# A change to a kernel

A Trainium2 kernel in raw Bass. Each change is traced through the code before it is run; then its result is given, and at the end why.

## The inputs

From the reference program:

~~~python
kernel_name = 'mk_seq_preln_d1_jaxref_r8_70b7c2'
~~~

The reference program's inputs, by name, type and shape:

~~~text
L0_attn_x: float32 [2, 1024, 256]
L0_attn_w_in: float32 [1024, 256]
L0_attn_w_out: float32 [256, 512]
L0_attn_conv_w: float32 [512, 1, 4]
L0_attn_conv_b: float32 [512]
L0_attn_D: float32 [512]
L0_ffn_wq: float32 [256, 2048]
L0_ffn_bq: float32 [2048]
L0_ffn_wk: float32 [256, 2048]
L0_ffn_bk: float32 [2048]
L0_ffn_wv: float32 [256, 2048]
L0_ffn_bv: float32 [2048]
L0_ffn_wo: float32 [2048, 256]
L0_ffn_bo: float32 [256]
L0_ffn_ln1_w: float32 [256]
L0_ffn_ln1_b: float32 [256]
L0_ffn_ln2_w: float32 [256]
L0_ffn_ln2_b: float32 [256]
L0_ffn_w_gate: float32 [256, 4]
L0_ffn_we1: float32 [4, 256, 256]
L0_ffn_be1: float32 [4, 256]
L0_ffn_we2: float32 [4, 256, 256]
L0_ffn_be2: float32 [4, 256]
~~~

## The kernel

This version passes the check below. Parts that the changes do not touch are left out, as marked.

~~~python
from contextlib import ExitStack
import concourse.bass as bass
from concourse import mybir
F32 = mybir.dt.float32
F32R = mybir.dt.float32r
BF16 = mybir.dt.bfloat16
ALU = mybir.AluOpType
ACT = mybir.ActivationFunctionType
AX = mybir.AxisListType
P = 128
BATCH, SEQ, D = 2, 1024, 256
TOK = BATCH * SEQ
DC = D // P
DI = 512
IB = DI // P
TAPS = 4
HEADS, HD = 16, 128
EXPERTS, EI = 4, 256
IC = EI // P
HALF = SEQ // 2
TG = HALF // P
GROUPS = TOK // HALF
QB = SEQ // P
SCALE = float(HD) ** -0.5
EPS = 1e-5
BIG = -1e30
WQK = 4 * P + 2
WOV = D + 1
def scores_width(i):
    return max(256, (i + 1) * P)
def score_banks(i):
    return 1 if scores_width(i) <= 512 else 2
def spread(buf, i):
    nb = score_banks(i)
    return buf[:, 0:nb, 0:scores_width(i) // nb]
def packed(buf, i):
    return buf[:, 0:scores_width(i)].rearrange("p (a n) -> p a n", a=score_banks(i))
CHUNKS = [(i, j, min(4, i + 1 - j)) for i in range(QB) for j in range(0, i + 1, 4)]
NCH = len(CHUNKS)
FIRST_CHUNK = [min(c for c in range(NCH) if CHUNKS[c][0] == i) for i in range(QB)]
LAST_CHUNK = [max(c for c in range(NCH) if CHUNKS[c][0] == i) for i in range(QB)]
CHUNKS_TO_HALF = [LAST_CHUNK[3] + 1, NCH]
PE_STEPS = [
    [("S", 0), ("V", 0)],
    [("S", 1), ("V", 1)],
    [("S", 2)],
    [("S", 3), ("Q", 0)],
    [("T", 0), ("S", 4), ("Q", 1)],
    [("T", 1)],
    [("T", 2), ("S", 5)],
    [("T", 3), ("Q", 2)],
    [("T", 4), ("S", 6)],
    [("O", 0), ("T", 5)],
    [("S", 7), ("W", 0), ("W", 1)],
    [("T", 6)],
    [("Q", 3)],
    [("T", 7)],
    [("O", 1)],
    [("W", 2), ("W", 3)],
]
FOLLOW = {
    "S": [("max", 0), ("exp", 0), ("recip", 1), ("norm", 1)],
    "V": [("v_hi", 0), ("v_lo", 0)],
    "Q": [("q_cos", 0), ("q_swap", 0), ("q_sin", 0), ("q_rope", 1), ("q_hi", 2), ("q_lo", 2)],
# ... lines 65 to 68 left out
MISC = [(op, k) for step in PE_STEPS for op, k in step if op in "VQOW"]
def unit_order():
    order, later = [], [[] for _ in range(len(PE_STEPS) + 4)]
    for n, step in enumerate(PE_STEPS):
        for op, k in step:
            parts = [("C", c) for c in range(FIRST_CHUNK[k], LAST_CHUNK[k] + 1)] if op == "T" else [(op, k)]
            for part, a in parts:
                order.append((part, a))
                for what, lag in FOLLOW[part]:
                    if lag:
                        later[n + lag].append((what, a))
                    else:
                        order.append((what, a))
        order += later[n]
    return order + [x for rest in later[len(PE_STEPS):] for x in rest]
UNIT = unit_order()
def wait(eng, sem, value):
    if not isinstance(value, int) or value > 0:
        eng.wait_ge(sem, value)
def conv_layer(nc, x, w_in_t, w_out_t, conv_par, ln1, ident_d, x2_d, h0_d, h1h, h1l, h1f):
    with ExitStack() as ctx:
        def sb(name, shape, dt=F32):
            return ctx.enter_context(nc.sbuf_tensor(name, shape, dt))
        def pb(name, shape, dt=F32):
            return ctx.enter_context(nc.psum_tensor(name, shape, dt))
        def sem(name):
            return ctx.enter_context(nc.semaphore("a_" + name))
        ident = sb("a_ident", [P, P])
# ... lines 97 to 102 left out
        woh = sb("woh", [P, IB, D], F32R)
        wol = sb("wol", [P, IB, D], F32R)
# ... lines 105 to 122 left out
        ps_t = pb("a_ps_t", [P, DC, HALF])
# ... lines 124 to 136 left out
        norm_done = sem("norm_done")
# ... lines 138 to 307 left out
def attention(nc, w_qk, w_v, w_ov, rope, ident_d, identb_d, mask_d, h1h, h1l, h1f, acc):
    with ExitStack() as ctx:
        def sb(name, shape, dt=F32):
            return ctx.enter_context(nc.sbuf_tensor(name, shape, dt))
        def pb(name, shape, dt=F32):
            return ctx.enter_context(nc.psum_tensor(name, shape, dt))
        def sem(name):
            return ctx.enter_context(nc.semaphore("b_" + name))
        ident = sb("b_ident", [P, P])
        identb = sb("b_identb", [P, P], BF16)
        mask = sb("b_mask", [P, 2 * P], BF16)
# ... lines 319 to 323 left out
        wv = sb("b_wv", [P, DC, P])
        wov = sb("b_wov", [P, WOV])
        woh = sb("b_woh", [P, D], F32R)
        wol = sb("b_wol", [P, D], F32R)
        bv = sb("b_bv", [P, 1])
        qkh = [sb(f"b_qkh{b}", [P, 2, SEQ], F32R) for b in range(BATCH)]
        qkl = [sb(f"b_qkl{b}", [P, 2, SEQ], F32R) for b in range(BATCH)]
        rot = sb("b_rot", [P, 2, HALF])
        swp = sb("b_swp", [P, 2, HALF])
        vh = sb("b_vh", [P, QB, HD], F32R)
        vl = sb("b_vl", [P, QB, HD], F32R)
        prob = [sb(f"b_prob{i}", [P, SEQ]) for i in range(4)]
        pth = [sb(f"b_pth{f}", [P, 4 * f + 4, HALF], F32R) for f in range(2)]
        ptl = [sb(f"b_ptl{f}", [P, 4 * f + 4, HALF], F32R) for f in range(2)]
        oh = [sb(f"b_oh{f}", [P, HALF], F32R) for f in range(2)]
        ol = [sb(f"b_ol{f}", [P, HALF], F32R) for f in range(2)]
        nmax = sb("b_nmax", [P, BATCH, QB])
        rsum = sb("b_rsum", [P, BATCH, QB])
        rinv = sb("b_rinv", [P, BATCH, QB])
        ps_s = [pb(f"b_ps_s{i}", [P, 2, HALF]) for i in range(2)]
        ps_t = pb("b_ps_t", [P, 2, HALF])
        ps_m = pb("b_ps_m", [P, 2, HALF])
        const_loaded = sem("const_loaded")
        qk_loaded = sem("qk_loaded")
        v_loaded = sem("v_loaded")
        ov_loaded = sem("ov_loaded")
        zeroed = sem("zeroed")
        wqk_hi, wqk_lo = sem("wqk_hi"), sem("wqk_lo")
        wo_hi, wo_lo = sem("wo_hi"), sem("wo_lo")
        s_done, max_done, exp_done = sem("s_done"), sem("max_done"), sem("exp_done")
        recip_done, norm_done = sem("recip_done"), sem("norm_done")
        t_done, p_hi, p_lo = sem("t_done"), sem("p_hi"), sem("p_lo")
        q_done, q_cos, q_swap, q_sin = sem("q_done"), sem("q_cos"), sem("q_swap"), sem("q_sin")
        q_rope, q_hi, q_lo = sem("q_rope"), sem("q_hi"), sem("q_lo")
        v_done, v_hi, v_lo = sem("v_done"), sem("v_hi"), sem("v_lo")
        o_done, o_hi, o_lo = sem("o_done"), sem("o_hi"), sem("o_lo")
        w_done, acc_done = sem("w_done"), sem("acc_done")
        EXP0, T0, P0, O0, W0, ACC0 = 2, NCH, 2, 2, 4, 4
        block = ctx.enter_context(nc.Block())
        @block.sync
        def _(sp):
            sp.sem_inc(exp_done, EXP0)
            sp.sem_inc(t_done, T0)
            sp.sem_inc(p_lo, P0)
            sp.sem_inc(o_done, O0)
            sp.sem_inc(w_done, W0)
            sp.sem_inc(acc_done, ACC0)
# ... lines 371 to 377 left out
            with sp.Fori(0, HEADS) as h:
# ... lines 379 to 384 left out
            sp.wait_ge(qk_loaded, 16 * (HEADS + 1))
            sp.wait_ge(ov_loaded, 16 * (HEADS + 1))
            sp.wait_ge(v_loaded, 16 * (HEADS + 1))
        def piece(k):
            return k % 2, k // 2
        @block.gpsimd
        def _(pool):
# ... lines 392 to 407 left out
            with pool.Fori(0, HEADS) as h:
                for b in range(BATCH):
                    for op, k in UNIT:
                        if op == "norm":
                            pool.wait_ge(recip_done, h * 16 + 8 * b + k + 1)
                            row = prob[k % 4][:, 0:(k + 1) * P]
                            nc.gpsimd.tensor_tensor(row, row, rinv[:, b, k:k + 1].to_broadcast([P, (k + 1) * P]),
                                                    ALU.mult).then_inc(norm_done, 1)
                        elif op == "q_sin":
                            sin(k, h * 8 + 4 * b + k + 5)
                        elif op == "q_rope":
                            rotate(k, h * 8 + 4 * b + k + 5)
        @block.scalar
        def _(act):
            def split_qk(n):
                act.wait_ge(qk_loaded, 16 * n)
# ... lines 424 to 427 left out
            def swap(k, n, free):
                which = piece(k)[0]
                act.wait_ge(q_cos, n)
                wait(act, q_rope, free)
                lo, hi = slice(0, HD // 2), slice(HD // 2, HD)
                for to, of in ((lo, hi), (hi, lo)):
                    ins = nc.scalar.activation(swp[to, k % 2, :], ps_m[of, q_bank(k), :], ACT.Identity,
# ... lines 435 to 441 left out
            q_bank = lambda k: k % 2
            split_qk(1)
            for k in range(4):
                swap(k, k + 1, k - 1)
                high(k, k + 1, qkh[0])
            q_bank = lambda k: MISC.index(("Q", k)) % 2
            with act.Fori(0, HEADS) as h:
                for b in range(BATCH):
                    if b == 0:
                        act.wait_ge(ov_loaded, h * 16 + 16)
                        act.wait_ge(w_done, h * 8 + 4)
                        nc.scalar.activation(woh[:], wov[:, 0:D], ACT.Copy).then_inc(wo_hi, 1)
                    else:
                        act.wait_ge(q_done, h * 8 + 8)
                        split_qk(h + 2)
                    for op, k in UNIT:
                        if op == "exp":
                            act.wait_ge(max_done, h * 16 + 8 * b + k + 1)
                            n = LAST_CHUNK[k - 4] + 1 + T0 if k >= 4 else LAST_CHUNK[k + 4] + 1
                            act.wait_ge(t_done, h * (2 * NCH) + NCH * b + n)
                            nc.scalar.activation(packed(prob[k % 4], k), spread(ps_s[k % 2], k), ACT.Exp,
                                                 bias=nmax[:, b, k:k + 1], accum_out=rsum[:, b, k:k + 1]).then_inc(exp_done, 1)
                        elif op == "p_hi":
                            i, j, n = CHUNKS[k]
                            f = i // 4
                            act.wait_ge(t_done, h * (2 * NCH) + NCH * b + k + 1 + T0)
                            act.wait_ge(o_done, h * 4 + 2 * b + f + 1)
                            nc.scalar.activation(pth[f][:, j:j + n, (i % 4) * P:(i % 4 + 1) * P],
                                                 ps_t[:, k % 2, 0:n * P].rearrange("p (n q) -> p n q", n=n),
                                                 ACT.Copy).then_inc(p_hi, 1)
                        elif op == "q_swap":
                            at = h * 8 + 4 * b + k + 5
                            swap(k, at, at - 2)
                        elif op == "q_hi":
                            high(k, h * 8 + 4 * b + k + 5, qkh[1 - b])
                        elif op == "v_hi":
                            act.wait_ge(v_done, h * 4 + 2 * b + k + 1)
                            act.wait_ge(o_done, h * 4 + 2 * b + 2)
                            nc.scalar.activation(vh[:, 4 * k:4 * k + 4, :],
                                                 ps_m[:, MISC.index(("V", k)) % 2, :].rearrange("p (n d) -> p n d", n=4),
                                                 ACT.Copy).then_inc(v_hi, 1)
                        elif op == "o_hi":
                            act.wait_ge(o_done, h * 4 + 2 * b + k + 1 + O0)
                            act.wait_ge(w_done, h * 8 + 4 * b + 2 * k + 2)
                            act.wait_ge(wo_lo, h + 1)
                            nc.scalar.activation(oh[k][:], ps_m[:, MISC.index(("O", k)) % 2, :], ACT.Identity,
                                                 bias=bv[:, 0:1]).then_inc(o_hi, 1)
        @block.vector
        def _(dve):
# ... lines 491 to 517 left out
            with dve.Fori(0, HEADS) as h:
                for b in range(BATCH):
                    if b == 0:
                        dve.wait_ge(wo_hi, h + 1)
                        nc.vector.tensor_tensor(wol[:], wov[:, 0:D], woh[:], ALU.subtract)
                        nc.vector.tensor_copy(bv[:], wov[:, D:D + 1]).then_inc(wo_lo, 1)
                    else:
                        dve.wait_ge(q_swap, h * 8 + 8)
                        split_qk(h + 2)
                        dve.wait_ge(wqk_lo, h + 2)
                    for op, k in UNIT:
                        if op == "max":
                            dve.wait_ge(s_done, h * 16 + 8 * b + k + 1)
                            nc.vector.tensor_reduce(nmax[:, b, k:k + 1], spread(ps_s[k % 2], k), AX.XY, ALU.max,
                                                    negate=True).then_inc(max_done, 1)
                        elif op == "recip":
                            dve.wait_ge(exp_done, h * 16 + 8 * b + k + 1 + EXP0)
                            nc.vector.reciprocal(rinv[:, b, k:k + 1], rsum[:, b, k:k + 1]).then_inc(recip_done, 1)
                        elif op == "p_lo":
                            i, j, n = CHUNKS[k]
                            f, q = i // 4, slice((i % 4) * P, (i % 4 + 1) * P)
                            dve.wait_ge(p_hi, h * (2 * NCH) + NCH * b + k + 1)
                            nc.vector.tensor_tensor(ptl[f][:, j:j + n, q],
                                                    ps_t[:, k % 2, 0:n * P].rearrange("p (n q) -> p n q", n=n),
                                                    pth[f][:, j:j + n, q], ALU.subtract).then_inc(p_lo, 1)
                        elif op == "q_cos":
                            times_cos(k, h * 8 + 4 * b + k + 5, MISC.index(("Q", k)) % 2)
                        elif op == "q_lo":
                            low(k, h * 8 + 4 * b + k + 5, qkh[1 - b], qkl[1 - b])
                        elif op == "v_lo":
                            dve.wait_ge(v_hi, h * 4 + 2 * b + k + 1)
                            nc.vector.tensor_tensor(vl[:, 4 * k:4 * k + 4, :],
                                                    ps_m[:, MISC.index(("V", k)) % 2, :].rearrange("p (n d) -> p n d", n=4),
                                                    vh[:, 4 * k:4 * k + 4, :], ALU.subtract).then_inc(v_lo, 1)
                        elif op == "o_lo":
                            dve.wait_ge(o_hi, h * 4 + 2 * b + k + 1)
                            nc.vector.scalar_tensor_tensor(out=ol[k][:], in0=ps_m[:, MISC.index(("O", k)) % 2, :],
                                                           scalar=bv[:, 0:1], in1=oh[k][:], op0=ALU.add,
                                                           op1=ALU.subtract).then_inc(o_lo, 1)
                        elif op == "acc":
                            dve.wait_ge(w_done, h * 8 + 4 * b + k + 1 + W0)
                            t = b * SEQ + (k // 2) * HALF
                            to = acc[:, k % 2, t:t + HALF]
                            nc.vector.tensor_tensor(to, ps_m[:, MISC.index(("W", k)) % 2, :], to, ALU.add).then_inc(acc_done, 1)
        @block.tensor
        def _(pe):
# ... lines 564 to 571 left out
            def bank_free(m, h, b):
                op, k = MISC[m - 2]
                if m < 2:
                    pe.wait_ge(acc_done, h * 8 + 4 * b + k + 1)
                    pe.wait_ge(q_swap, h * 8 + 4 * b + m + 3)
                elif op == "V":
                    pe.wait_ge(v_lo, h * 4 + 2 * b + k + 1)
                elif op == "Q":
                    pe.wait_ge(q_swap, h * 8 + 4 * b + k + 5)
                elif op == "O":
                    pe.wait_ge(o_lo, h * 4 + 2 * b + k + 1)
                else:
                    pe.wait_ge(acc_done, h * 8 + 4 * b + k + 1 + ACC0)
# ... lines 585 to 591 left out
            with pe.Fori(0, HEADS) as h:
                for b in range(BATCH):
                    for op, k in UNIT:
                        if (op, k) in MISC:
                            m = MISC.index((op, k))
                            bank = m % 2
                        if op == "S":
                            pe.wait_ge(q_lo, h * 8 + 4 * b + (2 if k < 4 else 4))
                            pe.wait_ge(exp_done, h * 16 + 8 * b + k + 1)
                            nb = score_banks(k)
                            w = scores_width(k) // nb
                            q = slice(k * P, (k + 1) * P)
                            for n, (l, r) in enumerate(((qkh, qkh), (qkh, qkl), (qkl, qkh))):
                                for g in range(nb):
                                    nc.tensor.matmul(ps_s[k % 2][:, g, 0:w], l[b][:, 0, q], r[b][:, 1, g * w:(g + 1) * w],
                                                     start=(n == 0), stop=(n == 2 and g < nb - 1))
                            mw = 2 * P if k == 0 else P
                            nc.tensor.matmul(ps_s[k % 2][:, nb - 1, w - mw:w], identb[:], mask[:, 0:mw],
                                             start=False, stop=True).then_inc(s_done, 1)
                        elif op == "C":
                            i, j, n = CHUNKS[k]
                            pe.wait_ge(norm_done, h * 16 + 8 * b + i + 1)
                            pe.wait_ge(p_lo, h * (2 * NCH) + NCH * b + k + 1)
                            for a in range(n):
                                ins = nc.tensor.transpose(ps_t[:, k % 2, a * P:(a + 1) * P],
                                                          prob[i % 4][:, (j + a) * P:(j + a + 1) * P], ident[:])
                            ins.then_inc(t_done, 1)
                        elif op == "V":
                            pe.wait_ge(v_loaded, h * 16 + 16)
                            bank_free(m, h, b)
                            for a in range(4):
                                t = b * SEQ + (4 * k + a) * P
                                for c in range(DC):
                                    ins = nc.tensor.matmul(ps_m[:, bank, a * HD:(a + 1) * HD], h1f[:, c, t:t + P], wv[:, c, :],
                                                           start=(c == 0), stop=(c == DC - 1))
                            ins.then_inc(v_done, 1)
                        elif op == "Q":
                            bank_free(m, h, b)
                            pe.wait_ge(wqk_lo, h + 1 + b)
                            project(k, 1 - b, bank)
                        elif op == "O":
                            bank_free(m, h, b)
                            pe.wait_ge(p_lo, h * (2 * NCH) + NCH * b + CHUNKS_TO_HALF[k] + P0)
                            pe.wait_ge(v_lo, h * 4 + 2 * b + k + 1)
                            last = 4 * k + 3
                            for j in range(last + 1):
                                q0 = min(max(0, j - 4 * k) * P, HALF - 2 * P)
                                for n, (l, r) in enumerate(((vh, pth), (vh, ptl), (vl, pth))):
                                    ins = nc.tensor.matmul(ps_m[:, bank, q0:HALF], l[:, j, :], r[k][:, j, q0:HALF],
                                                           start=(j == 0 and n == 0), stop=(j == last and n == 2))
                            ins.then_inc(o_done, 1)
                        elif op == "W":
                            bank_free(m, h, b)
                            f, d = k // 2, slice((k % 2) * P, (k % 2 + 1) * P)
                            pe.wait_ge(o_lo, h * 4 + 2 * b + f + 1)
                            pe.wait_ge(wo_lo, h + 1)
                            for n, (l, r) in enumerate(((woh, oh), (woh, ol), (wol, oh))):
                                ins = nc.tensor.matmul(ps_m[:, bank, :], l[:, d], r[f][:], start=(n == 0), stop=(n == 2))
                            ins.then_inc(w_done, 1)
def experts(nc, ln2, w_gate, w1, b1, w2, b2, bo, ident_d, x2_d, h0_d, acc, out):
    with ExitStack() as ctx:
        def sb(name, shape, dt=F32):
            return ctx.enter_context(nc.sbuf_tensor(name, shape, dt))
        def pb(name, shape, dt=F32):
            return ctx.enter_context(nc.psum_tensor(name, shape, dt))
        def sem(name):
            return ctx.enter_context(nc.semaphore("c_" + name))
        E = EXPERTS
        TILES = TOK // P
        ident = sb("c_ident", [P, P])
# ... lines 662 to 689 left out
        rest = sb("c_rest", [P, TILES, E])
# ... lines 691 to 722 left out
        HM = E * IC
        OUTS = 1 + E
# ... lines 725 to 952 left out
_CONSTS = ("ident", "identb", "mask", "rope")
def layer(nc, t, x2_d, h0_d, out):
    with ExitStack() as ctx:
        acc = ctx.enter_context(nc.sbuf_tensor("acc", [P, DC, TOK], F32))
        with ExitStack() as held:
            h1f = held.enter_context(nc.sbuf_tensor("h1f", [P, DC, TOK], F32))
            h1h = held.enter_context(nc.sbuf_tensor("h1h", [P, DC, TOK], F32R))
            h1l = held.enter_context(nc.sbuf_tensor("h1l", [P, DC, TOK], F32R))
# ... lines 961 to 963 left out
def kernel(**inputs):
# ... lines 965 to 971 left out
    def head_cols(w, h):
        return w[:, h * HD:(h + 1) * HD].reshape(DC, P, HD).transpose(1, 0, 2).reshape(P, DC * HD)
    heads = [min(h, HEADS - 1) for h in range(HEADS + 1)]
# ... lines 975 to 982 left out
    cos, sin = np.cos(angle), np.sin(angle)
    rope = np.stack([np.concatenate([cos, cos]), np.concatenate([-sin, sin])], 1).astype(np.float32)
    mask = np.where(np.arange(2 * P)[None] <= np.arange(P)[:, None], 0.0, BIG)
# ... lines 986 to 1005 left out
    for name, v in t.items():
        v = np.ascontiguousarray(v)
        arrays[name + "_dram"] = v
        aps[name] = nc.dram_tensor(name + "_dram", v.shape, mybir.dt.from_np(v.dtype), kind="ExternalInput").ap()
    x2_d = nc.dram_tensor("x2_scratch", (TOK, D), F32, kind="Internal").ap()
    h0_d = nc.dram_tensor("h0_scratch", (TOK, D), F32, kind="Internal").ap()
    out = nc.dram_tensor("out_dram", (TOK, D), F32, kind="ExternalOutput").ap()
# ... lines 1013 to 1016 left out
~~~

## The check

Each version is built for the chip and then run in the instruction-level simulator with its race detector on. The run must end, and the outputs must be finite and agree with the reference within bounds. A version can fail by a data race, a semaphore race, a deadlock, NaN or inf, wrong values, a read of memory that it has not written, or a refusal by the build. The simulator fills memory that was never written with NaN and refuses most reads of bytes that still belong to an earlier tile.

## Change 1, to the kernel above

~~~diff
--- before.py
+++ after.py
@@ -40,48 +40,74 @@
 FIRST_CHUNK = [min(c for c in range(NCH) if CHUNKS[c][0] == i) for i in range(QB)]
 LAST_CHUNK = [max(c for c in range(NCH) if CHUNKS[c][0] == i) for i in range(QB)]
 CHUNKS_TO_HALF = [LAST_CHUNK[3] + 1, NCH]
-PE_STEPS = [
-    [("S", 0), ("V", 0)],
-    [("S", 1), ("V", 1)],
-    [("S", 2)],
-    [("S", 3), ("Q", 0)],
-    [("T", 0), ("S", 4), ("Q", 1)],
-    [("T", 1)],
-    [("T", 2), ("S", 5)],
-    [("T", 3), ("Q", 2)],
-    [("T", 4), ("S", 6)],
-    [("O", 0), ("T", 5)],
-    [("S", 7), ("W", 0), ("W", 1)],
-    [("T", 6)],
-    [("Q", 3)],
-    [("T", 7)],
-    [("O", 1)],
-    [("W", 2), ("W", 3)],
+SLOT_WORK = [
+    [("S", 0, 0), ("T", 6, 1)],
+    [("Q", 0, 0)],
+    [("S", 1, 0), ("T", 7, 1)],
+    [("Q", 1, 0)],
+    [("T", 0, 0), ("S", 2, 0), ("O", 1, 1)],
+    [],
+    [("T", 1, 0), ("S", 3, 0), ("O", 2, 1)],
+    [("V", 0, 0)],
+    [("T", 2, 0), ("S", 4, 0), ("W", 2, 1), ("W", 3, 1)],
+    [("V", 1, 0), ("split_o", 0, 0)],
+    [("T", 3, 0), ("S", 5, 0), ("Q", 2, 0)],
+    [],
+    [("T", 4, 0), ("S", 6, 0), ("O", 0, 0)],
+    [("Q", 3, 0)],
+    [("T", 5, 0), ("S", 7, 0), ("W", 0, 0), ("split_qk", 0, 0)],
+    [("W", 1, 0)],
 ]
+SLOTS = len(SLOT_WORK)
 FOLLOW = {
     "S": [("max", 0), ("exp", 0), ("recip", 1), ("norm", 1)],
     "V": [("v_hi", 0), ("v_lo", 0)],
-    "Q": [("q_cos", 0), ("q_swap", 0), ("q_sin", 0), ("q_rope", 1), ("q_hi", 2), ("q_lo", 2)],
+    "Q": [("q_cos", 0), ("q_swap", 0), ("q_sin", 1), ("q_rope", 1), ("q_hi", 3), ("q_lo", 3)],
     "O": [("o_hi", 0), ("o_lo", 0)],
     "W": [("acc", 0)],
     "C": [("p_hi", 0), ("p_lo", 0)],
 }
-MISC = [(op, k) for step in PE_STEPS for op, k in step if op in "VQOW"]
+MISC = [(op, k) for slot in SLOT_WORK for op, k, _ in slot if op in "VQOW" and (op, k) != ("O", 2)]
+MISC_AGE = {(op, k): age for slot in SLOT_WORK for op, k, age in slot}
+def bank_of(op, k):
+    return MISC.index((op, k)) % 2
 def unit_order():
-    order, later = [], [[] for _ in range(len(PE_STEPS) + 4)]
-    for n, step in enumerate(PE_STEPS):
-        for op, k in step:
+    rows = [[] for _ in range(2 * SLOTS)]
+    for n, slot in enumerate(SLOT_WORK):
+        for op, k, age in slot:
             parts = [("C", c) for c in range(FIRST_CHUNK[k], LAST_CHUNK[k] + 1)] if op == "T" else [(op, k)]
             for part, a in parts:
-                order.append((part, a))
-                for what, lag in FOLLOW[part]:
-                    if lag:
-                        later[n + lag].append((what, a))
-                    else:
-                        order.append((what, a))
-        order += later[n]
-    return order + [x for rest in later[len(PE_STEPS):] for x in rest]
+                rows[n].append((part, a, age))
+                if (part, a) == ("O", 1):
+                    continue
+                for what, lag in FOLLOW.get(part, []):
+                    rows[n + lag].append((what, min(a, 1) if part == "O" else a, age))
+    late = [[(op, k, age + 1) for op, k, age in rows[SLOTS + n]] for n in range(SLOTS)]
+    return [x for n in range(SLOTS) for x in late[n] + rows[n]]
 UNIT = unit_order()
+UNITS = HEADS * BATCH
+class Unit:
+    def __init__(self, n, off):
+        self.n, self.off, self.b = n, off, off % BATCH
+    def count(self, each, k):
+        return self.n * (2 * each) + (self.off * each + k)
+    def head(self, more=0):
+        return self.n + (self.off + more) // BATCH
+def over_units(eng, work):
+    def slots(n, off):
+        for op, k, age in UNIT:
+            last = off - age == UNITS - 1 and isinstance(n, int)
+            if off < age and isinstance(n, int) or off == UNITS and not age:
+                continue
+            if last and op[0] in "Qq" or op == "split_o" and (off - age) % 2 or op == "split_qk" and (off - age) % 2:
+                continue
+            work(op, k, Unit(n, off - age))
+    slots(0, 0)
+    with eng.Fori(0, (UNITS - 2) // 2) as n:
+        slots(n, 1)
+        slots(n, 2)
+    slots(0, UNITS - 1)
+    slots(0, UNITS)
 def wait(eng, sem, value):
     if not isinstance(value, int) or value > 0:
         eng.wait_ge(sem, value)
@@ -358,16 +384,11 @@
         v_done, v_hi, v_lo = sem("v_done"), sem("v_hi"), sem("v_lo")
         o_done, o_hi, o_lo = sem("o_done"), sem("o_hi"), sem("o_lo")
         w_done, acc_done = sem("w_done"), sem("acc_done")
-        EXP0, T0, P0, O0, W0, ACC0 = 2, NCH, 2, 2, 4, 4
         block = ctx.enter_context(nc.Block())
+        def piece(k):
+            return k % 2, k // 2
         @block.sync
         def _(sp):
-            sp.sem_inc(exp_done, EXP0)
-            sp.sem_inc(t_done, T0)
-            sp.sem_inc(p_lo, P0)
-            sp.sem_inc(o_done, O0)
-            sp.sem_inc(w_done, W0)
-            sp.sem_inc(acc_done, ACC0)
             sp.dma_start(wqk[:], w_qk[0]).then_inc(qk_loaded, 16)
             sp.dma_start(cos_sin[:], rope).then_inc(const_loaded, 16)
             sp.dma_start(wv[:], w_v[0].rearrange("p (c n) -> p c n", c=DC)).then_inc(v_loaded, 16)
@@ -375,18 +396,13 @@
             sp.dma_start(ident[:], ident_d).then_inc(const_loaded, 16)
             sp.dma_start(identb[:], identb_d).then_inc(const_loaded, 16)
             sp.dma_start(mask[:], mask_d).then_inc(const_loaded, 16)
-            with sp.Fori(0, HEADS) as h:
+            with sp.Fori(0, HEADS - 1) as h:
                 sp.wait_ge(wqk_lo, h + 1)
                 sp.dma_start(wqk[:], w_qk[h + 1]).then_inc(qk_loaded, 16)
                 sp.wait_ge(wo_lo, h + 1)
                 sp.dma_start(wov[:], w_ov[h + 1]).then_inc(ov_loaded, 16)
                 sp.wait_ge(v_done, h * 4 + 4)
                 sp.dma_start(wv[:], w_v[h + 1].rearrange("p (c n) -> p c n", c=DC)).then_inc(v_loaded, 16)
-            sp.wait_ge(qk_loaded, 16 * (HEADS + 1))
-            sp.wait_ge(ov_loaded, 16 * (HEADS + 1))
-            sp.wait_ge(v_loaded, 16 * (HEADS + 1))
-        def piece(k):
-            return k % 2, k // 2
         @block.gpsimd
         def _(pool):
             nc.gpsimd.memset(acc[:], 0.0).then_inc(zeroed, 1)
@@ -405,33 +421,32 @@
             for k in range(4):
                 sin(k, k + 1)
                 rotate(k, k + 1)
-            with pool.Fori(0, HEADS) as h:
-                for b in range(BATCH):
-                    for op, k in UNIT:
-                        if op == "norm":
-                            pool.wait_ge(recip_done, h * 16 + 8 * b + k + 1)
-                            row = prob[k % 4][:, 0:(k + 1) * P]
-                            nc.gpsimd.tensor_tensor(row, row, rinv[:, b, k:k + 1].to_broadcast([P, (k + 1) * P]),
-                                                    ALU.mult).then_inc(norm_done, 1)
-                        elif op == "q_sin":
-                            sin(k, h * 8 + 4 * b + k + 5)
-                        elif op == "q_rope":
-                            rotate(k, h * 8 + 4 * b + k + 5)
+            def work(op, k, u):
+                if op == "norm":
+                    pool.wait_ge(recip_done, u.count(8, k + 1))
+                    row = prob[k % 4][:, 0:(k + 1) * P]
+                    nc.gpsimd.tensor_tensor(row, row, rinv[:, u.b, k:k + 1].to_broadcast([P, (k + 1) * P]),
+                                            ALU.mult).then_inc(norm_done, 1)
+                elif op == "q_sin":
+                    sin(k, u.count(4, k + 5))
+                elif op == "q_rope":
+                    rotate(k, u.count(4, k + 5))
+            over_units(pool, work)
         @block.scalar
         def _(act):
-            def split_qk(n):
-                act.wait_ge(qk_loaded, 16 * n)
+            def split_qk(loaded):
+                act.wait_ge(qk_loaded, loaded)
                 nc.scalar.activation(wqkh[:, 0:2, :], wqk[:, 0:2 * P].rearrange("p (c n) -> p c n", c=2), ACT.Copy,
                                      scale=SCALE)
                 nc.scalar.activation(wqkh[:, 2:4, :], wqk[:, 2 * P:4 * P].rearrange("p (c n) -> p c n", c=2),
                                      ACT.Copy).then_inc(wqk_hi, 1)
-            def swap(k, n, free):
+            def swap(k, n, bank):
                 which = piece(k)[0]
                 act.wait_ge(q_cos, n)
-                wait(act, q_rope, free)
+                wait(act, q_rope, n - 2)
                 lo, hi = slice(0, HD // 2), slice(HD // 2, HD)
                 for to, of in ((lo, hi), (hi, lo)):
-                    ins = nc.scalar.activation(swp[to, k % 2, :], ps_m[of, q_bank(k), :], ACT.Identity,
+                    ins = nc.scalar.activation(swp[to, k % 2, :], ps_m[of, bank, :], ACT.Identity,
                                                bias=bqk[of, which:which + 1])
                 ins.then_inc(q_swap, 1)
             def high(k, n, dst):
@@ -439,53 +454,45 @@
                 act.wait_ge(q_rope, n)
                 nc.scalar.activation(dst[:, which, half * HALF:(half + 1) * HALF], rot[:, k % 2, :],
                                      ACT.Copy).then_inc(q_hi, 1)
-            q_bank = lambda k: k % 2
-            split_qk(1)
+            split_qk(16)
             for k in range(4):
-                swap(k, k + 1, k - 1)
+                swap(k, k + 1, k % 2)
                 high(k, k + 1, qkh[0])
-            q_bank = lambda k: MISC.index(("Q", k)) % 2
-            with act.Fori(0, HEADS) as h:
-                for b in range(BATCH):
-                    if b == 0:
-                        act.wait_ge(ov_loaded, h * 16 + 16)
-                        act.wait_ge(w_done, h * 8 + 4)
-                        nc.scalar.activation(woh[:], wov[:, 0:D], ACT.Copy).then_inc(wo_hi, 1)
-                    else:
-                        act.wait_ge(q_done, h * 8 + 8)
-                        split_qk(h + 2)
-                    for op, k in UNIT:
-                        if op == "exp":
-                            act.wait_ge(max_done, h * 16 + 8 * b + k + 1)
-                            n = LAST_CHUNK[k - 4] + 1 + T0 if k >= 4 else LAST_CHUNK[k + 4] + 1
-                            act.wait_ge(t_done, h * (2 * NCH) + NCH * b + n)
-                            nc.scalar.activation(packed(prob[k % 4], k), spread(ps_s[k % 2], k), ACT.Exp,
-                                                 bias=nmax[:, b, k:k + 1], accum_out=rsum[:, b, k:k + 1]).then_inc(exp_done, 1)
-                        elif op == "p_hi":
-                            i, j, n = CHUNKS[k]
-                            f = i // 4
-                            act.wait_ge(t_done, h * (2 * NCH) + NCH * b + k + 1 + T0)
-                            act.wait_ge(o_done, h * 4 + 2 * b + f + 1)
-                            nc.scalar.activation(pth[f][:, j:j + n, (i % 4) * P:(i % 4 + 1) * P],
-                                                 ps_t[:, k % 2, 0:n * P].rearrange("p (n q) -> p n q", n=n),
-                                                 ACT.Copy).then_inc(p_hi, 1)
-                        elif op == "q_swap":
-                            at = h * 8 + 4 * b + k + 5
-                            swap(k, at, at - 2)
-                        elif op == "q_hi":
-                            high(k, h * 8 + 4 * b + k + 5, qkh[1 - b])
-                        elif op == "v_hi":
-                            act.wait_ge(v_done, h * 4 + 2 * b + k + 1)
-                            act.wait_ge(o_done, h * 4 + 2 * b + 2)
-                            nc.scalar.activation(vh[:, 4 * k:4 * k + 4, :],
-                                                 ps_m[:, MISC.index(("V", k)) % 2, :].rearrange("p (n d) -> p n d", n=4),
-                                                 ACT.Copy).then_inc(v_hi, 1)
-                        elif op == "o_hi":
-                            act.wait_ge(o_done, h * 4 + 2 * b + k + 1 + O0)
-                            act.wait_ge(w_done, h * 8 + 4 * b + 2 * k + 2)
-                            act.wait_ge(wo_lo, h + 1)
-                            nc.scalar.activation(oh[k][:], ps_m[:, MISC.index(("O", k)) % 2, :], ACT.Identity,
-                                                 bias=bv[:, 0:1]).then_inc(o_hi, 1)
+            def work(op, k, u):
+                if op == "split_o":
+                    act.wait_ge(ov_loaded, u.head() * 16 + 16)
+                    wait(act, w_done, u.count(4, 0))
+                    nc.scalar.activation(woh[:], wov[:, 0:D], ACT.Copy).then_inc(wo_hi, 1)
+                elif op == "split_qk":
+                    act.wait_ge(q_done, u.count(4, 8))
+                    split_qk(u.head(2) * 16 + 16)
+                elif op == "exp":
+                    act.wait_ge(max_done, u.count(8, k + 1))
+                    n = LAST_CHUNK[k - 4] + 1 if k >= 4 else LAST_CHUNK[k + 4] + 1 - NCH
+                    wait(act, t_done, u.count(NCH, n))
+                    nc.scalar.activation(packed(prob[k % 4], k), spread(ps_s[k % 2], k), ACT.Exp,
+                                         bias=nmax[:, u.b, k:k + 1], accum_out=rsum[:, u.b, k:k + 1]).then_inc(exp_done, 1)
+                elif op == "p_hi":
+                    i, j, n = CHUNKS[k]
+                    act.wait_ge(t_done, u.count(NCH, k + 1))
+                    nc.scalar.activation(pth[i // 4][:, j:j + n, (i % 4) * P:(i % 4 + 1) * P],
+                                         ps_t[:, k % 2, 0:n * P].rearrange("p (n q) -> p n q", n=n),
+                                         ACT.Copy).then_inc(p_hi, 1)
+                elif op == "q_swap":
+                    swap(k, u.count(4, k + 5), bank_of("Q", k))
+                elif op == "q_hi":
+                    high(k, u.count(4, k + 5), qkh[1 - u.b])
+                elif op == "v_hi":
+                    act.wait_ge(v_done, u.count(2, k + 1))
+                    nc.scalar.activation(vh[:, 4 * k:4 * k + 4, :],
+                                         ps_m[:, bank_of("V", k), :].rearrange("p (n d) -> p n d", n=4),
+                                         ACT.Copy).then_inc(v_hi, 1)
+                elif op == "o_hi":
+                    act.wait_ge(o_done, u.count(2, k + 1))
+                    act.wait_ge(wo_lo, u.head() + 1)
+                    nc.scalar.activation(oh[k][:], ps_m[:, bank_of("O", k), :], ACT.Identity,
+                                         bias=bv[:, 0:1]).then_inc(o_hi, 1)
+            over_units(act, work)
         @block.vector
         def _(dve):
             def split_qk(n):
@@ -515,50 +522,48 @@
             for k in range(4):
                 times_cos(k, k + 1, k % 2)
                 low(k, k + 1, qkh[0], qkl[0])
-            with dve.Fori(0, HEADS) as h:
-                for b in range(BATCH):
-                    if b == 0:
-                        dve.wait_ge(wo_hi, h + 1)
-                        nc.vector.tensor_tensor(wol[:], wov[:, 0:D], woh[:], ALU.subtract)
-                        nc.vector.tensor_copy(bv[:], wov[:, D:D + 1]).then_inc(wo_lo, 1)
-                    else:
-                        dve.wait_ge(q_swap, h * 8 + 8)
-                        split_qk(h + 2)
-                        dve.wait_ge(wqk_lo, h + 2)
-                    for op, k in UNIT:
-                        if op == "max":
-                            dve.wait_ge(s_done, h * 16 + 8 * b + k + 1)
-                            nc.vector.tensor_reduce(nmax[:, b, k:k + 1], spread(ps_s[k % 2], k), AX.XY, ALU.max,
-                                                    negate=True).then_inc(max_done, 1)
-                        elif op == "recip":
-                            dve.wait_ge(exp_done, h * 16 + 8 * b + k + 1 + EXP0)
-                            nc.vector.reciprocal(rinv[:, b, k:k + 1], rsum[:, b, k:k + 1]).then_inc(recip_done, 1)
-                        elif op == "p_lo":
-                            i, j, n = CHUNKS[k]
-                            f, q = i // 4, slice((i % 4) * P, (i % 4 + 1) * P)
-                            dve.wait_ge(p_hi, h * (2 * NCH) + NCH * b + k + 1)
-                            nc.vector.tensor_tensor(ptl[f][:, j:j + n, q],
-                                                    ps_t[:, k % 2, 0:n * P].rearrange("p (n q) -> p n q", n=n),
-                                                    pth[f][:, j:j + n, q], ALU.subtract).then_inc(p_lo, 1)
-                        elif op == "q_cos":
-                            times_cos(k, h * 8 + 4 * b + k + 5, MISC.index(("Q", k)) % 2)
-                        elif op == "q_lo":
-                            low(k, h * 8 + 4 * b + k + 5, qkh[1 - b], qkl[1 - b])
-                        elif op == "v_lo":
-                            dve.wait_ge(v_hi, h * 4 + 2 * b + k + 1)
-                            nc.vector.tensor_tensor(vl[:, 4 * k:4 * k + 4, :],
-                                                    ps_m[:, MISC.index(("V", k)) % 2, :].rearrange("p (n d) -> p n d", n=4),
-                                                    vh[:, 4 * k:4 * k + 4, :], ALU.subtract).then_inc(v_lo, 1)
-                        elif op == "o_lo":
-                            dve.wait_ge(o_hi, h * 4 + 2 * b + k + 1)
-                            nc.vector.scalar_tensor_tensor(out=ol[k][:], in0=ps_m[:, MISC.index(("O", k)) % 2, :],
-                                                           scalar=bv[:, 0:1], in1=oh[k][:], op0=ALU.add,
-                                                           op1=ALU.subtract).then_inc(o_lo, 1)
-                        elif op == "acc":
-                            dve.wait_ge(w_done, h * 8 + 4 * b + k + 1 + W0)
-                            t = b * SEQ + (k // 2) * HALF
-                            to = acc[:, k % 2, t:t + HALF]
-                            nc.vector.tensor_tensor(to, ps_m[:, MISC.index(("W", k)) % 2, :], to, ALU.add).then_inc(acc_done, 1)
+            def work(op, k, u):
+                if op == "split_o":
+                    dve.wait_ge(wo_hi, u.head() + 1)
+                    nc.vector.tensor_tensor(wol[:], wov[:, 0:D], woh[:], ALU.subtract)
+                    nc.vector.tensor_copy(bv[:], wov[:, D:D + 1]).then_inc(wo_lo, 1)
+                elif op == "split_qk":
+                    dve.wait_ge(q_swap, u.count(4, 8))
+                    split_qk(u.head(2) + 1)
+                    dve.wait_ge(wqk_lo, u.head(2) + 1)
+                elif op == "max":
+                    dve.wait_ge(s_done, u.count(8, k + 1))
+                    nc.vector.tensor_reduce(nmax[:, u.b, k:k + 1], spread(ps_s[k % 2], k), AX.XY, ALU.max,
+                                            negate=True).then_inc(max_done, 1)
+                elif op == "recip":
+                    dve.wait_ge(exp_done, u.count(8, k + 1))
+                    nc.vector.reciprocal(rinv[:, u.b, k:k + 1], rsum[:, u.b, k:k + 1]).then_inc(recip_done, 1)
+                elif op == "p_lo":
+                    i, j, n = CHUNKS[k]
+                    f, q = i // 4, slice((i % 4) * P, (i % 4 + 1) * P)
+                    dve.wait_ge(p_hi, u.count(NCH, k + 1))
+                    nc.vector.tensor_tensor(ptl[f][:, j:j + n, q],
+                                            ps_t[:, k % 2, 0:n * P].rearrange("p (n q) -> p n q", n=n),
+                                            pth[f][:, j:j + n, q], ALU.subtract).then_inc(p_lo, 1)
+                elif op == "q_cos":
+                    times_cos(k, u.count(4, k + 5), bank_of("Q", k))
+                elif op == "q_lo":
+                    low(k, u.count(4, k + 5), qkh[1 - u.b], qkl[1 - u.b])
+                elif op == "v_lo":
+                    dve.wait_ge(v_hi, u.count(2, k + 1))
+                    nc.vector.tensor_tensor(vl[:, 4 * k:4 * k + 4, :],
+                                            ps_m[:, bank_of("V", k), :].rearrange("p (n d) -> p n d", n=4),
+                                            vh[:, 4 * k:4 * k + 4, :], ALU.subtract).then_inc(v_lo, 1)
+                elif op == "o_lo":
+                    dve.wait_ge(o_hi, u.count(2, k + 1))
+                    nc.vector.scalar_tensor_tensor(out=ol[k][:], in0=ps_m[:, bank_of("O", k), :], scalar=bv[:, 0:1],
+                                                   in1=oh[k][:], op0=ALU.add, op1=ALU.subtract).then_inc(o_lo, 1)
+                elif op == "acc":
+                    dve.wait_ge(w_done, u.count(4, k + 1))
+                    t = u.b * SEQ + (k // 2) * HALF
+                    to = acc[:, k % 2, t:t + HALF]
+                    nc.vector.tensor_tensor(to, ps_m[:, bank_of("W", k), :], to, ALU.add).then_inc(acc_done, 1)
+            over_units(dve, work)
         @block.tensor
         def _(pe):
             def project(k, batch, bank):
@@ -569,19 +574,19 @@
                         ins = nc.tensor.matmul(ps_m[:, bank, :], w[:, 2 * which + c, :], r[:, c, t:t + HALF],
                                                start=(q + c == 0), stop=(q == 2 and c == DC - 1))
                 ins.then_inc(q_done, 1)
-            def bank_free(m, h, b):
-                op, k = MISC[m - 2]
-                if m < 2:
-                    pe.wait_ge(acc_done, h * 8 + 4 * b + k + 1)
-                    pe.wait_ge(q_swap, h * 8 + 4 * b + m + 3)
-                elif op == "V":
-                    pe.wait_ge(v_lo, h * 4 + 2 * b + k + 1)
-                elif op == "Q":
-                    pe.wait_ge(q_swap, h * 8 + 4 * b + k + 5)
-                elif op == "O":
-                    pe.wait_ge(o_lo, h * 4 + 2 * b + k + 1)
+            def bank_free(op, k, u):
+                m = MISC.index((op, k))
+                before, i = MISC[m - 2]
+                v = Unit(u.n, u.off + MISC_AGE[op, k] - MISC_AGE[before, i] - (m < 2))
+                if before == "V":
+                    wait(pe, v_lo, v.count(2, i + 1))
+                elif before == "Q":
+                    if not (isinstance(v.n, int) and v.off == UNITS - 1):
+                        wait(pe, q_swap, v.count(4, i + 5))
+                elif before == "O":
+                    wait(pe, o_lo, v.count(2, i + 1))
                 else:
-                    pe.wait_ge(acc_done, h * 8 + 4 * b + k + 1 + ACC0)
+                    wait(pe, acc_done, v.count(4, i + 1))
             pe.wait_ge(wqk_lo, 1)
             for k in range(4):
                 if k >= 2:
@@ -589,65 +594,62 @@
                 project(k, 0, k % 2)
             pe.wait_ge(const_loaded, 16 * 4)
             pe.wait_ge(zeroed, 5)
-            with pe.Fori(0, HEADS) as h:
-                for b in range(BATCH):
-                    for op, k in UNIT:
-                        if (op, k) in MISC:
-                            m = MISC.index((op, k))
-                            bank = m % 2
-                        if op == "S":
-                            pe.wait_ge(q_lo, h * 8 + 4 * b + (2 if k < 4 else 4))
-                            pe.wait_ge(exp_done, h * 16 + 8 * b + k + 1)
-                            nb = score_banks(k)
-                            w = scores_width(k) // nb
-                            q = slice(k * P, (k + 1) * P)
-                            for n, (l, r) in enumerate(((qkh, qkh), (qkh, qkl), (qkl, qkh))):
-                                for g in range(nb):
-                                    nc.tensor.matmul(ps_s[k % 2][:, g, 0:w], l[b][:, 0, q], r[b][:, 1, g * w:(g + 1) * w],
-                                                     start=(n == 0), stop=(n == 2 and g < nb - 1))
-                            mw = 2 * P if k == 0 else P
-                            nc.tensor.matmul(ps_s[k % 2][:, nb - 1, w - mw:w], identb[:], mask[:, 0:mw],
-                                             start=False, stop=True).then_inc(s_done, 1)
-                        elif op == "C":
-                            i, j, n = CHUNKS[k]
-                            pe.wait_ge(norm_done, h * 16 + 8 * b + i + 1)
-                            pe.wait_ge(p_lo, h * (2 * NCH) + NCH * b + k + 1)
-                            for a in range(n):
-                                ins = nc.tensor.transpose(ps_t[:, k % 2, a * P:(a + 1) * P],
-                                                          prob[i % 4][:, (j + a) * P:(j + a + 1) * P], ident[:])
-                            ins.then_inc(t_done, 1)
-                        elif op == "V":
-                            pe.wait_ge(v_loaded, h * 16 + 16)
-                            bank_free(m, h, b)
-                            for a in range(4):
-                                t = b * SEQ + (4 * k + a) * P
-                                for c in range(DC):
-                                    ins = nc.tensor.matmul(ps_m[:, bank, a * HD:(a + 1) * HD], h1f[:, c, t:t + P], wv[:, c, :],
-                                                           start=(c == 0), stop=(c == DC - 1))
-                            ins.then_inc(v_done, 1)
-                        elif op == "Q":
-                            bank_free(m, h, b)
-                            pe.wait_ge(wqk_lo, h + 1 + b)
-                            project(k, 1 - b, bank)
-                        elif op == "O":
-                            bank_free(m, h, b)
-                            pe.wait_ge(p_lo, h * (2 * NCH) + NCH * b + CHUNKS_TO_HALF[k] + P0)
-                            pe.wait_ge(v_lo, h * 4 + 2 * b + k + 1)
-                            last = 4 * k + 3
-                            for j in range(last + 1):
-                                q0 = min(max(0, j - 4 * k) * P, HALF - 2 * P)
-                                for n, (l, r) in enumerate(((vh, pth), (vh, ptl), (vl, pth))):
-                                    ins = nc.tensor.matmul(ps_m[:, bank, q0:HALF], l[:, j, :], r[k][:, j, q0:HALF],
-                                                           start=(j == 0 and n == 0), stop=(j == last and n == 2))
-                            ins.then_inc(o_done, 1)
-                        elif op == "W":
-                            bank_free(m, h, b)
-                            f, d = k // 2, slice((k % 2) * P, (k % 2 + 1) * P)
-                            pe.wait_ge(o_lo, h * 4 + 2 * b + f + 1)
-                            pe.wait_ge(wo_lo, h + 1)
-                            for n, (l, r) in enumerate(((woh, oh), (woh, ol), (wol, oh))):
-                                ins = nc.tensor.matmul(ps_m[:, bank, :], l[:, d], r[f][:], start=(n == 0), stop=(n == 2))
-                            ins.then_inc(w_done, 1)
+            pe.wait_ge(q_swap, 4)
+            def work(op, k, u):
+                if op in ("V", "Q", "O", "W") and (op, k) != ("O", 2):
+                    bank_free(op, k, u)
+                if op == "S":
+                    pe.wait_ge(q_lo, u.count(4, 2 if k < 4 else 4))
+                    wait(pe, exp_done, u.count(8, k - 1))
+                    nb = score_banks(k)
+                    w = scores_width(k) // nb
+                    q = slice(k * P, (k + 1) * P)
+                    for n, (l, r) in enumerate(((qkh, qkh), (qkh, qkl), (qkl, qkh))):
+                        for g in range(nb):
+                            nc.tensor.matmul(ps_s[k % 2][:, g, 0:w], l[u.b][:, 0, q], r[u.b][:, 1, g * w:(g + 1) * w],
+                                             start=(n == 0), stop=(n == 2 and g < nb - 1))
+                    mw = 2 * P if k == 0 else P
+                    nc.tensor.matmul(ps_s[k % 2][:, nb - 1, w - mw:w], identb[:], mask[:, 0:mw],
+                                     start=False, stop=True).then_inc(s_done, 1)
+                elif op == "C":
+                    i, j, n = CHUNKS[k]
+                    pe.wait_ge(norm_done, u.count(8, i + 1))
+                    wait(pe, p_lo, u.count(NCH, k - 1))
+                    for a in range(n):
+                        ins = nc.tensor.transpose(ps_t[:, k % 2, a * P:(a + 1) * P],
+                                                  prob[i % 4][:, (j + a) * P:(j + a + 1) * P], ident[:])
+                    ins.then_inc(t_done, 1)
+                elif op == "V":
+                    pe.wait_ge(v_loaded, u.head() * 16 + 16)
+                    for a in range(4):
+                        t = u.b * SEQ + (4 * k + a) * P
+                        for c in range(DC):
+                            ins = nc.tensor.matmul(ps_m[:, bank_of(op, k), a * HD:(a + 1) * HD], h1f[:, c, t:t + P],
+                                                   wv[:, c, :], start=(c == 0), stop=(c == DC - 1))
+                    ins.then_inc(v_done, 1)
+                elif op == "Q":
+                    pe.wait_ge(wqk_lo, u.head(1) + 1)
+                    project(k, 1 - u.b, bank_of(op, k))
+                elif op == "O":
+                    f = min(k, 1)
+                    pe.wait_ge(p_lo, u.count(NCH, CHUNKS_TO_HALF[f]))
+                    pe.wait_ge(v_lo, u.count(2, f + 1))
+                    last = 4 * f + 3
+                    for j in range(4 if k == 2 else 0, 8 if k == 2 else 4):
+                        q0 = min(max(0, j - 4 * f) * P, HALF - 2 * P)
+                        for n, (l, r) in enumerate(((vh, pth), (vh, ptl), (vl, pth))):
+                            ins = nc.tensor.matmul(ps_m[:, bank_of(op, f), q0:HALF], l[:, j, :], r[f][:, j, q0:HALF],
+                                                   start=(j == 0 and n == 0), stop=(j == last and n == 2))
+                    if k != 1:
+                        ins.then_inc(o_done, 1)
+                elif op == "W":
+                    f, d = k // 2, slice((k % 2) * P, (k % 2 + 1) * P)
+                    pe.wait_ge(o_lo, u.count(2, f + 1))
+                    pe.wait_ge(wo_lo, u.head() + 1)
+                    for n, (l, r) in enumerate(((woh, oh), (woh, ol), (wol, oh))):
+                        ins = nc.tensor.matmul(ps_m[:, bank_of(op, k), :], l[:, d], r[f][:], start=(n == 0), stop=(n == 2))
+                    ins.then_inc(w_done, 1)
+            over_units(pe, work)
 def experts(nc, ln2, w_gate, w1, b1, w2, b2, bo, ident_d, x2_d, h0_d, acc, out):
     with ExitStack() as ctx:
         def sb(name, shape, dt=F32):
@@ -971,7 +973,7 @@
         return v.reshape(chunks, P).T
     def head_cols(w, h):
         return w[:, h * HD:(h + 1) * HD].reshape(DC, P, HD).transpose(1, 0, 2).reshape(P, DC * HD)
-    heads = [min(h, HEADS - 1) for h in range(HEADS + 1)]
+    heads = range(HEADS)
     q_b, k_b, v_b = (per_partition(a[f"ffn_b{n}"], HEADS) for n in "qkv")
     w_qk = np.stack([np.concatenate([head_cols(a["ffn_wq"], h), head_cols(a["ffn_wk"], h), q_b[:, h:h + 1],
                                      k_b[:, h:h + 1]], 1) for h in heads])
~~~

### Trace

1. Hunks in order.
- Schedule: `PE_STEPS` becomes 16 `SLOT_WORK` slots with ages; `MISC` and `unit_order` are rewritten, `bank_of`, `Unit` and `over_units` are new (ps_m banks, all counts).
- Semaphores: the six preset `sem_inc` lines go.
- sync: the weight loop shrinks to `Fori(0, HEADS - 1)` and its three closing waits go (wqk, wov, wv).
- gpsimd: norm, sin and rotate take new counts.
- scalar: split_o and split_qk move into the slots; the `o_done` waits of p_hi and v_hi, and the `w_done` wait of o_hi, go (pth, vh, oh).
- vector: the same regrouping (wol, bv, ptl, vl, ol, acc).
- tensor: `bank_free` is rewritten; O is split into O1 and O2 (ps_m, ps_s, ps_t).
- inputs: `heads = range(HEADS)`, so w_qk, w_v and w_ov lose their 17th entry.

2. Banks. MISC is Q0, Q1, O1, V0, W2, W3, V1, Q2, O0, Q3, W0, W1, 12 entries; even positions use ps_m bank 0 and odd ones bank 1. O1 (slot 4) and O2 (slot 6) share bank 0, and no bank-0 user lies between them: V0 comes in slot 7 and uses bank 1. The open accumulation is safe.

3. Units. `slots(0, 0)` runs unit 0 without age 1. The loop has (32-2)//2 = 15 trips, n = 0..14, covering units 2n+1 and 2n+2, so 1..30. Then come `slots(0, 31)` and `slots(0, 32)`, the latter holding only age 1 of unit 31. Q3's q_hi and q_lo fall in row 16 and become age 1 of slot 0. Every unit is covered once.

4. Can p_hi overwrite pth while O still reads it? NCH is 4*1 + 4*2 = 12. pth[0] is last read by O2/O1's partner O0 in slot 12, and the next T0 is in slot 4 of the next unit. p_hi waits `t_done` for `u.count(NCH, k + 1)`, and the Trainium skill's TensorE page says MATMULs complete in program order, a transpose being a MATMUL. pth[1] is read by O1 and O2 in slots 4 and 6, before T4 in slot 12. `act.wait_ge(t_done, ...)` closes it; ptl follows through `p_hi`.

Correction of wording: pth[0] has O0 as its only reader on PE. The conclusion stands.

5. vh and oh. V0 and V1 (slots 7 and 9) come after O1 and O2 of the previous unit, so `v_done` orders the write of vh. oh[1] is read by W2 and W3 in slot 8 and rewritten only after the next O2; oh[0] is read by W0 and W1 and rewritten after the next O0. `o_done` closes both.

6. prob. exp of S2 needs T6 of the previous unit: LAST_CHUNK[6]+1-12 = 10-12 = -2, so at unit 1 `t_done` ≥ 10. T6 is in slot 0 and S2 in slot 4, so PE issues it first. S3 needs T7 (slot 2 before 6); S4..S7 need T0..T3 in earlier slots or earlier in PE order. No cycle there.

7. woh. split_o sits in slot 9 of even units and waits `w_done` ≥ 4u. W2 and W3 of unit u-1 are in slot 8, so PE has work to reach that count. o_hi of O0 then waits `wo_lo` ≥ head+1. The wait can be met.

8. Sync totals. qk_loaded gets 16 from `w_qk[0]` and 16 in each of 15 trips: 256 in all. The old code gave 16*17 = 272, as its removed closing wait `16 * (HEADS + 1)` confirms. The last trip, h = 14, waits wqk_lo ≥ 15 and loads w_qk[15]. No other printed line adds to qk_loaded; one line of sync stands between the printed hunks, evidently the first wov load, since `ov_loaded` needs its first 16.

9. Does any split_qk ask for more? It runs for even units. Unit 0: `u.head(2)` = 0 + 2//2 = 1, wait 32: wqk for head 1, fine. Unit 2 (n=0, off=2): head(2) = 2, wait 48, fine. Unit 28 (n=13, off=2): 13+2 = 15, wait 256, met by the final load. Unit 30 (n=14, off=2): 14 + 4//2 = 16, wait 16*16+16 = 272.

Is it skipped there? The filter is `op == "split_qk" and (off - age) % 2`; off - age = 2, giving 0. `last` needs off - age == 31 and an int n; neither holds. So ScalarE executes `act.wait_ge(qk_loaded, 272)` while the semaphore stops at 256. ScalarE never passes.

10. Consequence: ScalarE stops in slot 14 of unit 30, so the later exps of unit 31 never run. VectorE's split_qk of unit 30 needs wqk_hi from it (its body is partly left out; even without that, the later exp_done waits starve). PE then stops on `norm_done`. The kernel cannot end.

11. Remaining place: `bank_free` at the tail. In `slots(0, 32)`, O1 has u.off = 31; before = Q0, and v.off = 31 + 1 - 0 - 0 = 32. The guard tests `v.off == UNITS - 1`, i.e. 31, so PE waits q_swap ≥ 32*4+5 = 133. q_swap gets 4 at the start and 4 in each of units 0..30: 128. A second unmeetable wait, later in time.

12. Could a race show before? S waits exp_done `8u+k-1` for ps_s; C waits p_lo `12u+k-1` for ps_t; both are the two-back user. Q0's bank waits acc_done of W0 in unit u-1 (4u-3), correct. q_hi of Q0 overwrites qkh[1-b], read by S up to S7 of unit u-1; Q0 follows S7 on PE and q_rope descends from q_done. q_lo for S k<4 is 4u+2, which is Q0 and Q1 of that batch. bv is rewritten after `wo_hi`, behind the last o_hi on ScalarE's FIFO. split_qk waits q_done ≥ 4u+8, all four projections, before wqkh changes. No race in the printed lines.

13. Forecast: the counts up to unit 29 hold. The certain first failure is the unit 30 wait for qk_loaded 272 against 256, met on every schedule, with q_swap 133 against 128 behind it. The version should hang.

Verdict before the run: it deadlocks (chance of passing: 3 in 100).

### Result

The version failed with a data race.

~~~text
PsumBankConflict: PSUM bank conflict (core 0): PE WRITE(b_ps_m) and the earlier DVE READ(b_ps_m) both use PSUM bank 7, partitions 0-31, and nothing orders them: the earlier instruction is DVE instruction #309 and engine PE is only synchronized with DVE instructions through #308.
Prior Instruction I-1822 : DVE TensorTensor wait:S[b_v_hi]>=1 out=[dt.float32r@b_vl_set:[[1024, 128], [1, 512]]] in=[dt.float32@b_ps_m_set+512:[[1024, 128], [1, 512]], dt.float32r@b_vh_set:[[1024, 128], [1, 512]]] op=AluOpType.subtract  update:S[b_v_lo]++1
Current Instruction I-2408 :  PE Matmult wait:S[b_wqk_lo]>=1 out=[dt.float32@b_ps_m_set+512:[[1024, 128], [1, 512]]] in=[dt.float32r@h1h_set+1536:[[4096, 128], [1, 512]], dt.float32r@b_wqkh_set:[[512, 128], [1, 128]]] start_tensor_calc=True stop_tensor_calc=False tile_size=(128, 128) tile_position=(0, 0) 
~~~

## Trying a fix

The earlier instruction, waiting `b_v_hi` >= 1, is unit 0's v_lo of V0, reading ps_m bank 1 (+512). The current one reads h1h at 1536 = 1024 + 512 with weights at 0: unit 0's Q2, also bank 1. The new `bank_free` names W3 as predecessor, but that is unit -1: count -4 + 4 = 0, so `wait` drops it. V0 is the real predecessor. At the tail, O1 and W3 of unit 31 would await Q0 and V0 of unit 32 (q_swap 133 of 128, v_lo 65 of 64); unit 31 also drops waits behind its skipped Qs. A repair must walk back to the latest existing user; one `bank_free` rule covers both ends. Separately, unit 30's `split_qk` awaits 272 where loads give 256; a closing reload of the last head supplies it.

~~~diff
--- before.py
+++ after.py
@@ -404,4 +404,6 @@
                 sp.wait_ge(v_done, h * 4 + 4)
                 sp.dma_start(wv[:], w_v[h + 1].rearrange("p (c n) -> p c n", c=DC)).then_inc(v_loaded, 16)
+            sp.wait_ge(wqk_lo, HEADS)
+            sp.dma_start(wqk[:], w_qk[HEADS - 1]).then_inc(qk_loaded, 16)
         @block.gpsimd
         def _(pool):
@@ -577,11 +579,20 @@
             def bank_free(op, k, u):
                 m = MISC.index((op, k))
-                before, i = MISC[m - 2]
-                v = Unit(u.n, u.off + MISC_AGE[op, k] - MISC_AGE[before, i] - (m < 2))
+                group = u.off + MISC_AGE[op, k]
+                while True:
+                    m -= 2
+                    if m < 0:
+                        m += len(MISC)
+                        group -= 1
+                    if group < 0:
+                        return
+                    before, i = MISC[m]
+                    v = Unit(u.n, group - MISC_AGE[before, i])
+                    if not isinstance(v.n, int) or 0 <= v.off < UNITS - (before == "Q"):
+                        break
                 if before == "V":
                     wait(pe, v_lo, v.count(2, i + 1))
                 elif before == "Q":
-                    if not (isinstance(v.n, int) and v.off == UNITS - 1):
-                        wait(pe, q_swap, v.count(4, i + 5))
+                    wait(pe, q_swap, v.count(4, i + 5))
                 elif before == "O":
                     wait(pe, o_lo, v.count(2, i + 1))
~~~

Q2 of unit 0 now waits v_lo >= 1. Unit 31's O1 waits acc_done 125 and its W3 126, both reachable. Inside the loop the first candidate always exists, so its waits keep their values. The added load waits wqk_lo >= 16, reached in unit 28, and brings qk_loaded to 272 before unit 30 needs it; its split is unused. The remaining risk lies in left-out lines of `times_cos`, `sin` and `rotate` under the new lags. Chance of passing: 80 in 100.

The patched version passed the check.

The pass bears out the walk back to a user that runs: the race and the later stalls are gone, though no hunk was run alone and the patched version was not run on a chip. It cures the fault. It gives up a part of the change: the 17th wqk load returns, for a split whose result no Q reads. The other place is the schedule of `split_qk`, set so that no split runs after the last head's. The forecast's risk over `times_cos`, `sin` and `rotate` was a guess at left-out lines.

## Why change 1 failed

The Trainium skill's PSUM page gives the rule: a TensorE write and a VectorE read of one bank and quadrant must be ordered; by that page, overlap on a chip raises `PSUM_COLLISION` and corrupts data. Whether they would overlap in time was not run. Before the change every unit ran the whole MISC list, and presets such as `ACC0` covered the start. For the stalls the rule is that a wait for at least a count needs that many increments.

The trace in hindsight. No step ran `bank_free` for unit 0. Step 12 checked the steady state, "Q0's bank waits acc_done of W0 in unit u-1", then closed with "No race in the printed lines"; step 13 added "the counts up to unit 29 hold". Both took it that `MISC[m - 2]` always ran. Step 13's "certain first failure" at unit 30 fails for the same reason: the race comes in unit 0. Step 3 had already noted that unit 0 runs without age 1; the skipped W3 follows from that.

The stalls of steps 9 and 11 recount correctly but come later, and the first run never reached them. Step 11 missed a third, W3 of unit 31 waiting for V0 of a unit 32 that does not exist. The patched version has none of them: `bank_free` accepts only a user that runs, and the added load raises `qk_loaded` to the 272 that unit 30 asks for.

To carry over. When a pipelined schedule skips work in its first and last units, evaluate each bank-reuse wait for those units: a wait on a skipped user can fall to 0 and vanish, leaving the bank's real last reader unordered, or can ask for a count never reached.
